# Edge phase rewritten on plain fp32 matmuls, with the attention factor and node index row kept in PSUM

A Trainium2 kernel in raw Bass, reviewed for correctness before it was run.

## The reference

~~~python
import numpy as np
import jax
import jax.numpy as jnp
def _softmax(x, axis=-1):
    return jax.nn.softmax(x, axis=axis)
def _gelu(x):
    return jax.nn.gelu(x, approximate=True)
def _silu(x):
    return jax.nn.silu(x)
def _sigmoid(x):
    return jax.nn.sigmoid(x)
def _layernorm(x, axis=-1, eps=1e-05):
    m = jnp.mean(x, axis=axis, keepdims=True)
    v = jnp.var(x, axis=axis, keepdims=True)
    return (x - m) / jnp.sqrt(v + eps)
def _scatter_add(tgt, idx, src, axis=0):
    return tgt.at[idx].add(src)
def _segment_sum(src, seg, n):
    return jax.ops.segment_sum(src, seg, n)
kernel_name = 'mk_gnn_ffn_d1_gnn_r8_59fa8b'
def setup_inputs(seed: int=0):
    np.random.seed(seed)
    _w = jnp.asarray
    def _rec_inputs():
        import jax
        import jax.numpy as jnp
        _gk = jax.random.key(seed)
        x = -0.0003713 + 1 * jax.random.normal(jax.random.fold_in(_gk, 1), (6250, 256), jnp.float32)
        src = jax.random.randint(jax.random.fold_in(_gk, 2), (200000,), 0, 6250, jnp.int32)
        dst = jnp.minimum((6250 * jax.random.uniform(jax.random.fold_in(_gk, 3), (200000,)) ** 2.0).astype(jnp.int32), 49999)
        _o = jnp.argsort(dst, stable=True)
        src = src[_o]
        dst = dst[_o]
        return (x, src, dst)
    x, src, dst = _rec_inputs()
    def _L0_gnn_setup():
        import jax, jax.numpy as jnp
        import numpy as np
        N, E, FIN, H, FO = (6250, 100000, 256, 8, 32)
        key = jax.random.key(seed)
        ks = jax.random.split(key, 7)
        node_features = jax.random.normal(ks[0], (N, FIN), dtype=jnp.float32)
        edge_index = jax.random.randint(ks[1], (2, E), 0, N, dtype=jnp.int32).astype(jnp.int64)
        Wp = jax.random.normal(ks[2], (H * FO, FIN), dtype=jnp.float32) * (1.0 / np.sqrt(FIN))
        a_src = jax.random.normal(ks[3], (1, H, FO), dtype=jnp.float32) * 0.1
        a_trg = jax.random.normal(ks[4], (1, H, FO), dtype=jnp.float32) * 0.1
        Wskip = jax.random.normal(ks[5], (H * FO, FIN), dtype=jnp.float32) * (1.0 / np.sqrt(FIN))
        bias = jnp.zeros((H * FO,), dtype=jnp.float32)
        return {'node_features': node_features, 'edge_index': edge_index, 'Wp': Wp, 'a_src': a_src, 'a_trg': a_trg, 'Wskip': Wskip, 'bias': bias}
    _L0_gnn_all = _L0_gnn_setup()
    _L0_gnn_in = {k: v for k, v in _L0_gnn_all.items() if k in ('Wp', 'a_src', 'a_trg', 'Wskip', 'bias')}
    del _L0_gnn_all
    def _L0_ffn_setup():
        import jax, jax.numpy as jnp
        import numpy as np
        TOP_K = 2
        LN_EPS = 1e-05
        key = jax.random.key(seed)
        ks = jax.random.split(key, 8)
        B, S, D, E, H = (16, 1024, 256, 8, 1024)
        x = jax.random.normal(ks[0], (B, S, D), dtype=jnp.float32)
        Wr = jax.random.normal(ks[1], (D, E), dtype=jnp.float32) * 0.1
        br = jnp.zeros((E,), dtype=jnp.float32)
        ln_g = jnp.ones((E, D), dtype=jnp.float32)
        ln_b = jnp.zeros((E, D), dtype=jnp.float32)
        W1 = jax.random.normal(ks[2], (E, D, H), dtype=jnp.float32) * (1.0 / np.sqrt(D))
        b1 = jnp.zeros((E, H), dtype=jnp.float32)
        W2 = jax.random.normal(ks[3], (E, H, D), dtype=jnp.float32) * (1.0 / np.sqrt(H))
        b2 = jnp.zeros((E, D), dtype=jnp.float32)
        return {'x': x, 'Wr': Wr, 'br': br, 'ln_g': ln_g, 'ln_b': ln_b, 'W1': W1, 'b1': b1, 'W2': W2, 'b2': b2}
    _L0_ffn_all = _L0_ffn_setup()
    _L0_ffn_in = {k: v for k, v in _L0_ffn_all.items() if k in ('Wr', 'br', 'ln_g', 'ln_b', 'W1', 'b1', 'W2', 'b2')}
    del _L0_ffn_all
    return {'x': x, 'src': src, 'dst': dst, 'L0_gnn_Wp': _L0_gnn_in['Wp'], 'L0_gnn_a_src': _L0_gnn_in['a_src'], 'L0_gnn_a_trg': _L0_gnn_in['a_trg'], 'L0_gnn_Wskip': _L0_gnn_in['Wskip'], 'L0_gnn_bias': _L0_gnn_in['bias'], 'L0_ffn_Wr': _L0_ffn_in['Wr'], 'L0_ffn_br': _L0_ffn_in['br'], 'L0_ffn_ln_g': _L0_ffn_in['ln_g'], 'L0_ffn_ln_b': _L0_ffn_in['ln_b'], 'L0_ffn_W1': _L0_ffn_in['W1'], 'L0_ffn_b1': _L0_ffn_in['b1'], 'L0_ffn_W2': _L0_ffn_in['W2'], 'L0_ffn_b2': _L0_ffn_in['b2']}
def reference(x, src, dst, L0_gnn_Wp, L0_gnn_a_src, L0_gnn_a_trg, L0_gnn_Wskip, L0_gnn_bias, L0_ffn_Wr, L0_ffn_br, L0_ffn_ln_g, L0_ffn_ln_b, L0_ffn_W1, L0_ffn_b1, L0_ffn_W2, L0_ffn_b2):
    import jax
    import jax.numpy as jnp
    def _L0_gnn_ref(node_features, edge_index, Wp, a_src, a_trg, Wskip, bias):
        import jax, jax.numpy as jnp
        import numpy as np
        N, E, FIN, H, FO = (6250, 100000, 256, 8, 32)
        x = node_features
        src, trg = (edge_index[0], edge_index[1])
        proj = (x @ Wp.T).reshape(-1, H, FO)
        scores_src = jnp.sum(proj * a_src, axis=-1)
        scores_trg = jnp.sum(proj * a_trg, axis=-1)
        s = scores_src[src] + scores_trg[trg]
        s = jax.nn.leaky_relu(s, negative_slope=0.2)
        s = s - jnp.max(s)
        exp_s = jnp.exp(s)
        denom = jax.ops.segment_sum(exp_s, trg, num_segments=N)
        attn = exp_s / (denom[trg] + 1e-16)
        weighted = proj[src] * attn[:, :, None]
        out = jax.ops.segment_sum(weighted, trg, num_segments=N)
        out = out + (x @ Wskip.T).reshape(-1, H, FO)
        out = out.reshape(-1, H * FO) + bias
        return jax.nn.elu(out)
    def _L0_ffn_ref(x, Wr, br, ln_g, ln_b, W1, b1, W2, b2):
        import jax, jax.numpy as jnp
        import numpy as np
        TOP_K = 2
        LN_EPS = 1e-05
        B, S, D = x.shape
        N = B * S
        xt = x.reshape(N, D)
        logits = xt @ Wr + br
        probs = jax.nn.softmax(logits, axis=-1)
        top_p, top_idx = jax.lax.top_k(probs, TOP_K)
        weights = top_p / top_p.sum(axis=-1, keepdims=True)
        mu = xt.mean(axis=-1, keepdims=True)
        var = ((xt - mu) ** 2).mean(axis=-1, keepdims=True)
        xn = (xt - mu) * jax.lax.rsqrt(var + LN_EPS)
        xe = xn[None, :, :] * ln_g[:, None, :] + ln_b[:, None, :]
        h = jax.nn.gelu(jnp.einsum('end,edh->enh', xe, W1) + b1[:, None, :], approximate=False)
        y = jnp.einsum('enh,ehd->end', h, W2) + b2[:, None, :]
        y_tok = jnp.transpose(y, (1, 0, 2))
        sel = jnp.take_along_axis(y_tok, top_idx[:, :, None], axis=1)
        out = (weights[:, :, None] * sel).sum(axis=1)
        return out.reshape(B, S, D)
    edge_index = jnp.stack([src, dst])
    x = x + _L0_gnn_ref(_layernorm(x, axis=-1), edge_index, L0_gnn_Wp, L0_gnn_a_src, L0_gnn_a_trg, L0_gnn_Wskip, L0_gnn_bias)
    x = x + _L0_ffn_ref(_layernorm(x, axis=-1)[None], L0_ffn_Wr, L0_ffn_br, L0_ffn_ln_g, L0_ffn_ln_b, L0_ffn_W1, L0_ffn_b1, L0_ffn_W2, L0_ffn_b2)[0]
    return x
_drawn_inputs = setup_inputs
def setup_inputs(seed=0):
    import zlib
    import numpy as np
    out = dict(_drawn_inputs(seed))
    spreads = {'L0_gnn_bias': (0.0, 0.1),
     'L0_ffn_br': (0.0, 0.1),
     'L0_ffn_ln_g': (1.0, 0.2),
     'L0_ffn_ln_b': (0.0, 0.1),
     'L0_ffn_b1': (0.0, 0.1),
     'L0_ffn_b2': (0.0, 0.1)}
    factors = {}
    for name, (base, spread) in spreads.items():
        noise = np.random.default_rng([zlib.crc32(name.encode()), seed]).standard_normal(out[name].shape)
        drawn = base * np.exp(spread * noise) if base else spread * noise
        out[name] = jnp.asarray(drawn.astype(out[name].dtype))
    for name, factor in factors.items():
        out[name] = (out[name] * factor).astype(out[name].dtype)
    return out
~~~

## The kernel before

This version passed the check below.

Parts that the change does not touch are left out, as marked.

~~~python
from contextlib import ExitStack
import concourse.bass as bass
from concourse import mybir
F32 = mybir.dt.float32
F32R = mybir.dt.float32r
BF16 = mybir.dt.bfloat16
I32 = mybir.dt.int32
U32 = mybir.dt.uint32
ALU = mybir.AluOpType
ACT = mybir.ActivationFunctionType
X = mybir.AxisListType.X
P = 128
N, D = 6250, 256
E = 200000
H, FO = 8, 32
NX, HID = 8, 1024
LN_EPS = 1e-5
SLOPE = 0.2
DEN_EPS = 1e-16
NP = 125
NT = N // NP
NODE_PARTS = (slice(0, 112), slice(112, NP))
KD = D // P
ROW = D + H
SUB = 128
SET, K = 3, 3
G = SET * K
DIV_BITS = 14
DIV_BY = -(-(1 << DIV_BITS) // G)
Q = 4
EROW = Q * SUB
ST = H + 2
NSUB = -(-E // SUB)
EC = -(-E // (P * EROW))
EFULL = E // EROW
ETAIL = E - EFULL * EROW
COLS = EC * P * Q
NO_NODE = 16384
BIG = 4096
BY_TABLE = "the chip's own tables hold it, clamped to this range"
TOK = 256
HALF = TOK // P
JH = HID // P
CAP = -(-(N + TOK) // TOK) * TOK
FILL = TOK
XROW = D + 1
# ... lines 47 to 52 left out
def gnn_ffn(nc, x, src, dst, Wp, a_src, a_trg, Wskip, bias, Wr, br, ln_g, ln_b, W1, b1, W2, b2, out):
    table = nc.dram_tensor("proj_table", (N, ROW), F32).ap()
    skip_rows = nc.dram_tensor("skip_rows", (N, D), F32).ap()
    xg = nc.dram_tensor("tokens_by_expert", (NX * CAP, XROW), F32).ap()
    y2 = nc.dram_tensor("results_by_token", (2 * N + P, D), F32).ap()
    with ExitStack() as ctx:
        def sb(name, shape, dt=F32):
            return ctx.enter_context(nc.sbuf_tensor(name, shape, dt))
        bank = [ctx.enter_context(nc.psum_tensor(f"bank{k}", [P, 512], F32)) for k in range(8)]
        m = dict(
            iota=sb("iota", [P, P]), iota_p=sb("iota_p", [P, 1]), ident=sb("ident", [P, P]),
            lower=sb("lower", [P, P]), ones=sb("ones", [P, P]), zero16=sb("zero16", [P, ROW], BF16),
            begun=ctx.enter_context(nc.semaphore("begun")), block_start=sb("block_start", [P, NT + 1]),
            cap_row=sb("cap_row", [P, NX]), ident_r=sb("ident_r", [P, P], F32R),
            st=sb("st", [NP, NT + 1, ST]), st_parts=sb("st_parts", [NP, NT + 1, 2, ST], F32R),
            acc=sb("acc", [NP, NT, ROW]), neg_bound=sb("neg_bound", [P, 1]),
            ln_eps=sb("ln_eps", [P, 1]), eps=sb("eps", [P, 1]),
            gaps=sb("gaps", [NP, NT]), warm=[sb(f"warm{k}", [P, 1]) for k in range(3)], weights=sb("weights", [NP, NT, 2]),
            result_row=sb("result_row", [NP, NT, 2]), counts=sb("counts", [1, NX, 4], I32),
            br=sb("br", [NP, NX]), wr=sb("wr", [P, KD, NX]),
        )
        with ExitStack() as edge_ctx:
            def esb(name, shape, dt=F32):
                return edge_ctx.enter_context(nc.sbuf_tensor(name, shape, dt))
# ... lines 77 to 84 left out
def edge_tables(nc, m, bank, src, dst):
    with ExitStack() as ctx:
        def sb(name, shape, dt=F32):
            return ctx.enter_context(nc.sbuf_tensor(name, shape, dt))
        def sem(name):
            return ctx.enter_context(nc.semaphore(name))
# ... lines 91 to 109 left out
        def _(pool):
            nc.gpsimd.iota(iota[:], [[1, P]], base=0, channel_multiplier=0,
                           allow_small_or_imprecise_dtypes=True).then_inc(iota_done, 1)
            nc.gpsimd.iota(m["iota_p"][:], [[0, 1]], base=0, channel_multiplier=1,
                           allow_small_or_imprecise_dtypes=True).then_inc(iota_done, 1)
            nc.gpsimd.iota(m["result_row"][:], [[2 * NP, NT], [1, 2]], base=0, channel_multiplier=2,
                           allow_small_or_imprecise_dtypes=True).then_inc(iota_done, 1)
            nc.gpsimd.iota(number[:], [[P * Q, EC], [1, Q]], base=1, channel_multiplier=Q,
                           allow_small_or_imprecise_dtypes=True).then_inc(iota_done, 1)
            nc.gpsimd.iota(starts[:], [[NP, NT]], base=0, channel_multiplier=0,
                           allow_small_or_imprecise_dtypes=True).then_inc(iota_done, 1)
        @block.sync
        def _(sp):
# ... lines 123 to 134 left out
        def _(dve):
# ... lines 136 to 142 left out
            nc.vector.memset(raw["src"][:, EC - 1, :], 0).then_inc(consts, 1)
            nc.vector.memset(m["ones"][:], 1.0).then_inc(m["begun"], 1)
            nc.vector.memset(m["zero16"][:], 0.0)
            nc.vector.memset(m["st"][:], 1.0)
            nc.vector.memset(m["ln_eps"][:], LN_EPS)
            dve.wait_ge(iota_done, 5)
            nc.vector.tensor_scalar(ident[:], iota[:], m["iota_p"][:], None, ALU.is_equal).then_inc(consts, 1)
            nc.vector.tensor_scalar(m["lower"][:], iota[:], m["iota_p"][:], None, ALU.is_gt).then_inc(consts, 1)
            nc.vector.tensor_scalar(m["ident_r"][:], iota[:], m["iota_p"][:], None, ALU.is_equal)
            nc.vector.memset(m["block_start"][:, NT:NT + 1], 0.0)
            nc.vector.tensor_copy(m["block_start"][:, 0:NT], starts[:]).then_inc(consts, 1)
            nc.vector.tensor_scalar(m["cap_row"][:], iota[:, 0:NX], float(CAP), None, ALU.mult).then_inc(consts, 1)
            dve.wait_ge(loaded, 16 * 6)
            for name in ("dst", "src"):
                nc.vector.tensor_copy(rows[name][:], raw[name][:]).then_inc(pe_input, 1)
            for c in range(EC):
                dve.wait_ge(turned, 2 * c + 1)
# ... lines 160 to 182 left out
            settle()
            nc.vector.tensor_reduce(best[:], scored[:], X, ALU.max).then_inc(pe_input, 1)
            dve.wait_ge(pe_step, 1)
            nc.vector.tensor_reduce(best_col[:], bank[4][0:2 * NT, 0:P], X, ALU.max).then_inc(pe_input, 1)
            dve.wait_ge(pe_step, 2)
            LAST, FIRST, LO, END, CNT, GE, GS, ZERO = range(8)
# ... lines 189 to 220 left out
        def _(pe):
            pe.wait_ge(consts, 3)
            for c in range(EC):
                for k, name in enumerate(("dst", "src")):
# ... lines 225 to 228 left out
                    for j in range(Q):
                        mm = nc.tensor.transpose(bank[2 * (c % 2) + k][:, j * P:(j + 1) * P],
                                                 rows[name][:, c, j * P:(j + 1) * P], ident[:])
                    mm.then_inc(turned, 1)
            pe.wait_ge(pe_input, 3)
            nc.tensor.transpose(bank[4][0:2 * NT, 0:P], best[:].rearrange("p a b -> p (a b)"),
                                ident[:]).then_inc(pe_step, 1)
            pe.wait_ge(pe_input, 4)
            nc.tensor.matmul(bank[5][0:1, 0:2 * NT], best_col[:], ident[0:2 * NT, 0:2 * NT],
                             start=True, stop=True).then_inc(pe_step, 1)
        @block.scalar
        def _(act):
# ... lines 241 to 244 left out
def node_phase(nc, m, bank, x, Wp, a_src, a_trg, Wskip, bias, Wr, br, table, skip_rows):
    with ExitStack() as ctx:
        def sb(name, shape, dt=F32):
            return ctx.enter_context(nc.sbuf_tensor(name, shape, dt))
        def sem(name):
            return ctx.enter_context(nc.semaphore(name))
        def sems(name, n=2):
            return [sem(f"{name}{k}") for k in range(n)]
        wp, wskip = sb("wp", [P, KD, D]), sb("wskip", [P, KD, D])
# ... lines 254 to 256 left out
        w_table, w_skip = sb("w_table", [P, KD, ROW]), sb("w_skip", [P, KD, ROW])
        xin, xn, xt = sb("xin", [NP, 2, D]), sb("xn", [NP, 2, D]), sb("xt", [P, 2, KD, NP])
        stats, mv = sb("stats", [NP, 2, 6]), sb("mv", [NP, 2, 2])
        std, rstd = sb("std", [NP, 2]), sb("rstd", [NP, 2])
        trow, srow = sb("trow", [NP, 2, ROW]), sb("srow", [NP, 2, D])
        maxima, top, bound = sb("maxima", [NP, 2, H]), sb("top", [P, 2]), sb("bound", [P, 2])
        begun, st_high = m["begun"], sem("st_high")
        w_loaded, heads_zero, heads = sem("w_loaded"), sem("heads_zero"), sem("heads")
        w_turned, w_ready, max_step, max_pe = sem("w_turned"), sem("w_ready"), sem("max_step"), sem("max_pe")
        x_loaded, norm_step, std_done, xn_ready = (sems(s) for s in ("x_loaded", "norm_step", "std_done", "xn_ready"))
        xt_psum, xt_ready, projected, trow_ready, srow_ready, dve_out = (sems(s) for s in (
            "xt_psum", "xt_ready", "projected", "trow_ready", "srow_ready", "dve_out"))
        trow_stored, srow_stored = sems("trow_stored"), sems("srow_stored")
        block = ctx.enter_context(nc.Block())
        LOADS = 7
        @block.sync
        def _(sp):
            sp.dma_start(wp[:], Wp.rearrange("(c p) d -> p c d", p=P)).then_inc(w_loaded, 16)
            sp.dma_start(wskip[:], Wskip.rearrange("(c p) d -> p c d", p=P)).then_inc(w_loaded, 16)
            with nc.allow_non_contiguous_dma(reason="256 words, once"):
                for k, a in enumerate((a_src, a_trg)):
                    sp.dma_start(a_cols[:, k, :], a.rearrange("o (c q) f -> (q f) (o c)", c=KD)).then_inc(w_loaded, 16)
            sp.dma_start(bias_b[:], bias.rearrange("(o d) -> o d", o=1).to_broadcast([NP, D])).then_inc(w_loaded, 16)
            sp.dma_start(m["wr"][:], Wr.rearrange("(k p) e -> p k e", p=P)).then_inc(w_loaded, 16)
            sp.dma_start(m["br"][:], br.rearrange("(o e) -> o e", o=1).to_broadcast([NP, NX])).then_inc(w_loaded, 16)
            with sp.Fori(0, NT // 2) as i:
                for u in range(2):
# ... lines 284 to 286 left out
        def _(dve):
# ... lines 288 to 297 left out
            for k in range(KD):
                dve.wait_ge(w_turned, k + 1)
                for w, b, s in ((w_table, 3 * k, 0), (w_skip, 3 * k + 1, H)):
                    nc.vector.tensor_copy(w[:, k, 0:D], bank[b][:, 0:D]).then_inc(w_ready, 1)
                    nc.vector.tensor_copy(w[:, k, D:ROW], bank[3 * k + 2][:, s:s + H]).then_inc(w_ready, 1)
            def normalize(i):
                for u in range(2):
                    dve.wait_ge(x_loaded[u], 16 * (i + 1))
                    nc.vector.bn_stats(stats[:, u, :], xin[:, u, :]).then_inc(norm_step[u], 1)
                    after = value_of(dve, 3 * i + 1)
                    dve.wait_ge(begun, 1)
                    dve.wait_ge(norm_step[u], after)
                    nc.vector.bn_aggr(mv[:, u, :], stats[:, u, :]).then_inc(norm_step[u], 1)
# ... lines 311 to 314 left out
                    nc.vector.tensor_scalar(xn[:, u, :], xin[:, u, :], mv[:, u, 0:1], rstd[:, u:u + 1],
                                            ALU.subtract, ALU.mult).then_inc(xn_ready[u], 1)
            def results(i):
                for u in range(2):
# ... lines 319 to 332 left out
            normalize(0)
            with dve.Fori(0, NT // 2 - 1) as i:
                normalize(i + 1)
                results(i)
            results(NT // 2 - 1)
            dve.wait_ge(dve_out[1], NT)
            nc.vector.tensor_copy(m["st_parts"][:, :, 0], m["st"][:]).then_inc(st_high, 1)
            dve.wait_ge(st_high, 1)
            nc.vector.tensor_tensor(m["st_parts"][:, :, 1], m["st"][:], m["st_parts"][:, :, 0].bitcast(F32), ALU.subtract)
            nc.vector.tensor_reduce(top[0:NP, :], maxima[:], X, ALU.max).then_inc(max_step, 1)
            dve.wait_ge(max_pe, 1)
            nc.vector.tensor_reduce(bound[0:2, 0:1], bank[6][0:2, 0:NP], X, ALU.max).then_inc(max_step, 1)
            dve.wait_ge(max_pe, 2)
            nc.vector.tensor_copy(bound[:, 1:2], bank[7][:, 0:1]).then_inc(max_step, 1)
            dve.wait_ge(max_step, 3)
            nc.vector.tensor_scalar(top[:, 0:1], bound[:, 1:2], SLOPE, None, ALU.mult).then_inc(max_step, 1)
            dve.wait_ge(max_step, 4)
            nc.vector.tensor_tensor(top[:, 1:2], top[:, 0:1], bound[:, 1:2], ALU.max).then_inc(max_step, 1)
# ... lines 351 to 353 left out
        def _(pe):
            pe.wait_ge(w_loaded, 16 * LOADS)
            for k in range(KD):
# ... lines 357 to 362 left out
                for c in range(KD):
                    mm = nc.tensor.matmul(bank[3 * k + 2][:, 0:2 * H], wp[:, c, at], a_heads[:, c, :],
                                          start=(c == 0), stop=(c == KD - 1))
                mm.then_inc(w_turned, 1)
            pe.wait_ge(w_ready, 4 * KD)
            def turn(i):
                for u in range(2):
                    pe.wait_ge(xn_ready[u], i + 1)
                    pe.wait_ge(xt_ready[u], i)
                    for k in range(KD):
                        mm = nc.tensor.transpose(bank[u][:, k * P:k * P + NP], xn[:, u, k * P:(k + 1) * P],
                                                 m["ident"][0:NP, 0:NP])
                    mm.then_inc(xt_psum[u], 1)
            def project(i):
                for u in range(2):
# ... lines 378 to 380 left out
                    for w, b in ((w_table, 2 + u), (w_skip, 4 + u)):
                        for k in range(KD):
                            mm = nc.tensor.matmul(bank[b][0:NP, 0:ROW], xt[:, u, k, :], w[:, k, :],
                                                  start=(k == 0), stop=(k == KD - 1))
                    mm.then_inc(projected[u], 1)
            turn(0)
            with pe.Fori(0, NT // 2 - 1) as i:
# ... lines 388 to 390 left out
            pe.wait_ge(max_step, 1)
            nc.tensor.transpose(bank[6][0:2, 0:NP], top[0:NP, :], m["ident"][0:NP, 0:NP]).then_inc(max_pe, 1)
            pe.wait_ge(max_step, 2)
            nc.tensor.matmul(bank[7][:, 0:1], m["ones"][0:2, :], bound[0:2, 0:1], start=True,
                             stop=True).then_inc(max_pe, 1)
        @block.scalar
        def _(act):
            act.wait_ge(begun, 1)
            nc.scalar.activation(m["warm"][1][:], m["ln_eps"][:], ACT.Sqrt)
            def deviations(i):
# ... lines 401 to 409 left out
            def results(i, u):
# ... lines 411 to 413 left out
                act.wait_ge(dve_out[u], 2 * i)
                nc.scalar.copy(trow[:, u, :], bank[2 + u][0:NP, 0:ROW]).then_inc(trow_ready[u], 1)
            def store(i, u):
                t = 2 * i + u
# ... lines 418 to 437 left out
def edge_phase(nc, m, bank, table):
    with ExitStack() as ctx:
        def sb(name, shape, dt=F32):
            return ctx.enter_context(nc.sbuf_tensor(name, shape, dt))
        def sem(name):
            return ctx.enter_context(nc.semaphore(name))
        def sems(*names):
            return [[sem(f"{name}{k}") for k in range(K)] for name in names]
        def tiles(name, shape, dt=F32):
            return [sb(f"{name}{k}", shape, dt) for k in range(K)]
        idx, rows = tiles("idx", [P, SET], I32), tiles("rows", [P, SET, ROW])
        onehot, onehot_t = tiles("onehot", [P, SET, NP], F32R), tiles("onehot_t", [NP, SET * P], F32R)
        half_score, raw_score, score = (tiles(name, [P, SET, H]) for name in ("half_score", "raw_score", "score"))
        weighed = tiles("weighed", [P, SET, ROW])
        high, low = tiles("high", [P, SET, ROW], F32R), tiles("low", [P, SET, ROW], F32R)
        masked, runmax = tiles("masked", [P, SET, H]), tiles("runmax", [P, SET, H])
        top, peak = sb("edge_top", [P, K + 1]), sb("peak", [1, 1])
        acc_bank, turn_bank = bank[0], bank[1:1 + K]
        z = [b[:, 0:SET * 2 * ST].rearrange("p (s h) -> p s h", s=SET) for b in bank[1 + K:1 + 2 * K]]
        idx_ready, gathered, onehot_ready, turned, turn_copied, z_ready = sems(
            "idx_ready", "gathered", "onehot_ready", "turned", "turn_copied", "z_ready")
        half_added, added, scored, weight_ready, rounded = sems("half_added", "added", "scored", "weight_ready", "rounded")
        weighed_done, max_done, low_done, sum_done = sems(
            "weighed_done", "max_done", "low_done", "sum_done")
        begun = m["begun"]
        block_summed, acc_done = sem("block_summed"), sem("acc_done")
        peak_dve = sem("peak_dve")
        block = ctx.enter_context(nc.Block())
        def over_steps(engine, b, body):
            _, (lo, first, last, next_lo) = nc.values_load_multi_w_load_instructions(
# ... lines 468 to 480 left out
        def _(pool):
            def gather(s, *_):
                now = value_of(pool, s)
                for k in range(K):
                    pool.wait_ge(begun, 1)
                    pool.wait_ge(idx_ready[k], now)
                    pool.wait_ge(weighed_done[k], now)
                    for i in range(SET):
                        nc.gpsimd.indirect_dma_start(
# ... lines 490 to 496 left out
                    gather(s)
        @block.tensor
        def _(pe):
            def turn(k, s):
                pe.wait_ge(onehot_ready[k], s)
                for i in range(SET):
                    mm = nc.tensor.matmul(turn_bank[k][0:NP, i * P:(i + 1) * P], onehot[k][:, i, :],
                                          m["ident_r"][:], start=True, stop=True)
                mm.then_inc(turned[k], 1)
            def target_scores(k, s, b):
                pe.wait_ge(turn_copied[k], s)
                pe.wait_ge(max_done[k], 2 * s)
                for i in range(SET):
                    mm = nc.tensor.matmul(z[k][:, i, :], onehot_t[k][:, i * P:(i + 1) * P],
                                          m["st_parts"][:, bass.ds(b, 1)].rearrange("p a c h -> p (a c h)"),
                                          start=True, stop=True)
                mm.then_inc(z_ready[k], 1)
            def sum_high(k, s):
                pe.wait_ge(rounded[k], s)
                for i in range(SET):
                    nc.tensor.matmul(acc_bank[0:NP, 0:ROW], onehot[k][:, i, :], high[k][:, i, :],
                                     start=False, stop=False, skip_group_check=True)
            def sum_low(k, s):
                pe.wait_ge(low_done[k], s + 1)
                for i in range(SET):
                    mm = nc.tensor.matmul(acc_bank[0:NP, 0:ROW], onehot[k][:, i, :], low[k][:, i, :],
                                          start=False, stop=False, skip_group_check=True)
                mm.then_inc(sum_done[k], 1)
            def body(s, col, next_col, next_b, b):
                turn(2, s)
                sum_high(0, s)
                target_scores(2, s, b)
                sum_low(0, s)
                sum_high(1, s)
                turn(0, s + 1)
                sum_low(1, s)
                target_scores(0, s + 1, next_b)
                sum_high(2, s)
                turn(1, s + 1)
                sum_low(2, s)
                target_scores(1, s + 1, next_b)
            for k in range(K):
                pe.sem_inc(sum_done[k], 1)
            for k in range(2):
                turn(k, 1)
                target_scores(k, 1, 0)
            with pe.Fori(0, NT) as b:
                pe.wait_ge(acc_done, b + 1)
                nc.tensor.matmul(acc_bank[0:NP, 0:ROW], m["zero16"][:, 0:NP], m["zero16"][:], start=True,
                                 stop=False, skip_group_check=True)
                over_steps(pe, b, lambda s, col, next_col, next_b: body(s, col, next_col, next_b, b))
                nc.tensor.matmul(acc_bank[0:NP, 0:ROW], m["zero16"][:, 0:NP], m["zero16"][:], start=False,
                                 stop=True, skip_group_check=True).then_inc(block_summed, 1)
            pe.wait_ge(peak_dve, K + 1)
            nc.tensor.transpose(bank[7][0:1, 0:P], top[:, K:K + 1], m["ident"][:]).then_inc(block_summed, 1)
            pe.wait_ge(peak_dve, K + 2)
            nc.tensor.matmul(bank[7][:, P:P + 1], m["ones"][0:1, :], peak[:], start=True, stop=True).then_inc(block_summed, 1)
        @block.vector
        def _(dve):
            def compare(k, s, col, b):
                dve.wait_ge(sum_done[k], s)
                shape = [P, SET, NP]
                nc.vector.scalar_tensor_tensor(
                    onehot[k][:], m["iota"][:, 0:NP].unsqueeze(1).to_broadcast(shape),
                    m["block_start"][:, bass.ds(b, 1)],
                    m["dst_tab"][:, bass.ds(col + k * SET, SET)].unsqueeze(2).to_broadcast(shape),
                    ALU.add, ALU.is_equal).then_inc(onehot_ready[k], 1)
            def add(k, s):
                dve.wait_ge(z_ready[k], s)
                dve.wait_ge(gathered[k], 16 * SET * s)
                nc.vector.tensor_tensor(half_score[k][:], rows[k][:, :, D:ROW], z[k][:, :, 0:H], ALU.add
                                        ).then_inc(half_added[k], 1)
                dve.wait_ge(half_added[k], s)
                nc.vector.tensor_tensor(raw_score[k][:], half_score[k][:], z[k][:, :, ST:ST + H], ALU.add
                                        ).then_inc(added[k], 1)
                dve.wait_ge(added[k], s)
                nc.vector.scalar_tensor_tensor(score[k][:], raw_score[k][:], SLOPE, raw_score[k][:],
                                               ALU.mult, ALU.max).then_inc(scored[k], 1)
            def weigh(k, s):
                dve.wait_ge(weight_ready[k], s)
                shape = [P, SET, H, FO]
                nc.vector.tensor_tensor(
                    weighed[k][:, :, 0:D].rearrange("p s (h f) -> p s h f", h=H),
                    rows[k][:, :, 0:D].rearrange("p s (h f) -> p s h f", h=H),
                    weighed[k][:, :, D:ROW].unsqueeze(3).to_broadcast(shape), ALU.mult).then_inc(weighed_done[k], 1)
            def largest(k, s):
                nc.vector.tensor_tensor(masked[k][:], weighed[k][:, :, D:ROW],
                                        z[k][:, :, H:H + 1].to_broadcast([P, SET, H]), ALU.mult
                                        ).then_inc(max_done[k], 1)
                dve.wait_ge(max_done[k], 2 * s + 1)
                nc.vector.tensor_tensor(runmax[k][:], runmax[k][:], masked[k][:], ALU.max).then_inc(max_done[k], 1)
            def remainder(k, s):
                dve.wait_ge(rounded[k], s)
                nc.vector.tensor_tensor(low[k][:], weighed[k][:], high[k][:].bitcast(F32), ALU.subtract
                                        ).then_inc(low_done[k], 1)
            def body(s, col, next_col, next_b, b):
                add(0, s)
                weigh(0, s)
                compare(2, s, col, b)
                add(1, s)
                largest(0, s)
                remainder(0, s)
                weigh(1, s)
                add(2, s)
                largest(1, s)
                remainder(1, s)
                compare(0, s + 1, next_col, next_b)
                weigh(2, s)
                largest(2, s)
                compare(1, s + 1, next_col, next_b)
                remainder(2, s)
            for k in range(K):
                for used in (weighed_done, max_done, low_done):
                    dve.sem_inc(used[k], 1)
                nc.vector.memset(runmax[k][:], 0.0).then_inc(max_done[k], 1)
            _, (lo,) = nc.values_load_multi_w_load_instructions(
                m["ranges"][0:1, 0, 0:1], engines=[dve.engine], min_val=0, max_val=NSUB)
            for k in range(2):
                compare(k, 1, lo, 0)
            with dve.Fori(0, NT) as b:
                over_steps(dve, b, lambda s, col, next_col, next_b: body(s, col, next_col, next_b, b))
            dve.wait_ge(block_summed, NT)
            for k in range(K):
                nc.vector.tensor_reduce(top[:, k:k + 1], runmax[k][:].rearrange("p s h -> p (s h)"), X, ALU.max
                                        ).then_inc(peak_dve, 1)
            dve.wait_ge(peak_dve, K)
            nc.vector.tensor_reduce(top[:, K:K + 1], top[:, 0:K], X, ALU.max).then_inc(peak_dve, 1)
            dve.wait_ge(block_summed, NT + 1)
            nc.vector.tensor_reduce(peak[:], bank[7][0:1, 0:P], X, ALU.max).then_inc(peak_dve, 1)
            dve.wait_ge(block_summed, NT + 2)
            nc.vector.tensor_scalar(m["eps"][:], bank[7][:, P:P + 1], DEN_EPS, None, ALU.mult)
        @block.scalar
        def _(act):
            def indices(k, s, col):
                nc.scalar.copy(idx[k][:], m["src_tab"][:, bass.ds(col + k * SET, SET)]).then_inc(idx_ready[k], 1)
            def copy_turned(k, s):
                act.wait_ge(turned[k], s)
                nc.scalar.copy(onehot_t[k][:], turn_bank[k][0:NP, 0:SET * P]).then_inc(turn_copied[k], 1)
            def exponentials(k, s):
                act.wait_ge(scored[k], s)
                act.wait_ge(low_done[k], s)
                nc.scalar.activation(weighed[k][:, :, D:ROW], score[k][:], ACT.Exp, bias=m["neg_bound"][:]
                                     ).then_inc(weight_ready[k], 1)
            def round_off(k, s):
                act.wait_ge(weighed_done[k], s + 1)
                act.wait_ge(sum_done[k], s)
                nc.scalar.copy(high[k][:], weighed[k][:]).then_inc(rounded[k], 1)
            def body(s, col, next_col, next_b, b):
                exponentials(0, s)
                indices(0, s + 1, next_col)
                round_off(0, s)
                exponentials(1, s)
                indices(1, s + 1, next_col)
                copy_turned(2, s)
                round_off(1, s)
                exponentials(2, s)
                indices(2, s + 1, next_col)
                copy_turned(0, s + 1)
                round_off(2, s)
                copy_turned(1, s + 1)
            act.sem_inc(acc_done, 1)
            nc.scalar.activation(m["warm"][0][:], m["neg_bound"][:], ACT.Exp)
            _, (lo,) = nc.values_load_multi_w_load_instructions(
                m["ranges"][0:1, 0, 0:1], engines=[act.engine], min_val=0, max_val=NSUB)
            for k in range(K):
# ... lines 662 to 669 left out
def route_phase(nc, m, bank, x, skip_rows, xg):
    with ExitStack() as ctx:
        def sb(name, shape, dt=F32):
            return ctx.enter_context(nc.sbuf_tensor(name, shape, dt))
        def sem(name):
            return ctx.enter_context(nc.semaphore(name))
        def sems(name, n=2):
            return [sem(f"{name}{k}") for k in range(n)]
        xin, skin = sb("r_xin", [NP, 2, D]), sb("r_skin", [NP, 2, D])
# ... lines 679 to 704 left out
        PAIRS = NT // 2
        MEANS = 2 + PAIRS
        @block.sync
        def _(sp):
            def pair(rows, i):
                return rows[bass.ds(i * 2 * NP, 2 * NP), :].rearrange("(u p) d -> p u d", u=2)
            with sp.Fori(0, PAIRS) as i:
# ... lines 712 to 724 left out
        def _(dve):
# ... lines 726 to 737 left out
            RES_STEPS = 7
            with dve.Fori(0, PAIRS) as i:
                steps = [0]
                def step(ins):
                    steps[0] += 1
                    ins.then_inc(res_step, 1)
                def settle(constant=None):
                    count = value_of(dve, steps[0] + i * RES_STEPS)
                    if constant is not None:
# ... lines 747 to 756 left out
                settle()
                nc.vector.tensor_scalar(low[:], att[:], 0.0, None, ALU.min).then_inc(low_ready, 1)
                dve.wait_ge(ex_ready, i + 1)
                step(nc.vector.scalar_tensor_tensor(att[:], att[:], 0.0, ex[:], ALU.max, ALU.add))
# ... lines 761 to 763 left out
                after = value_of(dve, i + 1)
                dve.wait_ge(begun, 1)
                dve.wait_ge(x_used, after)
                for u in range(2):
# ... lines 768 to 772 left out
                settle()
                nc.vector.tensor_copy(mv[:, bass.ds(2 * i, 2), :], mv_pair[:]).then_inc(norm_dve, 1)
                assert steps[0] == RES_STEPS, steps[0]
            dve.wait_ge(norm_act, 1)
            nc.vector.reciprocal(rstd1[:], std1[:]).then_inc(norm_dve, 1)
            dve.wait_ge(norm_dve, MEANS + 1)
            nc.vector.tensor_tensor(var2[:], rstd1[:], rstd1[:], ALU.mult).then_inc(norm_dve, 1)
            dve.wait_ge(norm_dve, MEANS + 2)
            nc.vector.tensor_tensor(var2[:], var2[:], mv[:, :, 1], ALU.mult).then_inc(norm_dve, 1)
            dve.wait_ge(norm_act, 2)
            nc.vector.reciprocal(rstd2[:], std2[:]).then_inc(norm_dve, 1)
            dve.wait_ge(norm_dve, MEANS + 4)
            nc.vector.tensor_tensor(rstd12[:], rstd1[:], rstd2[:], ALU.mult).then_inc(norm_dve, 1)
            dve.wait_ge(norm_dve, MEANS + 5)
            PER = 14
            def x1_of(t):
                return m["acc"][:, bass.ds(t, 1), 0:D].rearrange("p a d -> p (a d)")
            def first_norm(i):
                for u in range(2):
                    t = 2 * i + u
                    dve.wait_ge(xlt_psum[u], i)
                    nc.vector.tensor_scalar(xl[:, u, :], x1_of(t), m_v(mv, t)[:, 0:1], rstd1[:, bass.ds(t, 1)],
                                            ALU.subtract, ALU.mult).then_inc(xl_ready[u], 1)
            def route(i, more):
                done = [0]
                def step(ins):
                    done[0] += 1
                    ins.then_inc(dve_step, 1)
                def settle(constant=None):
                    count = value_of(dve, done[0] + i * PER)
                    if constant is not None:
# ... lines 804 to 836 left out
                for u in range(2):
# ... lines 838 to 845 left out
                    nc.vector.tensor_scalar(xn[:, u, 0, 0:D], x1_of(t), m_v(mv, t)[:, 0:1], rstd12[:, bass.ds(t, 1)],
                                            ALU.subtract, ALU.mult).then_inc(xn_first[u], 1)
                assert done[0] == PER, done[0]
            first_norm(0)
# ... lines 850 to 860 left out
            CNT, UP, TILES, GE, GS, ZERO = range(6)
# ... lines 862 to 878 left out
        def _(act):
            with act.Fori(0, PAIRS) as i:
                act.wait_ge(low_ready, i + 1)
                nc.scalar.activation(ex[:], low[:], ACT.Exp).then_inc(ex_ready, 1)
            act.wait_ge(norm_dve, MEANS)
            nc.scalar.activation(std1[:], mv[:, :, 1], ACT.Sqrt, bias=m["ln_eps"][0:NP, :]).then_inc(norm_act, 1)
            act.wait_ge(norm_dve, MEANS + 3)
            nc.scalar.activation(std2[:], var2[:], ACT.Sqrt, bias=m["ln_eps"][0:NP, :]).then_inc(norm_act, 1)
            def copy_turned(i):
                for u in range(2):
# ... lines 889 to 891 left out
            def second_copy(i):
                for u in range(2):
                    act.wait_ge(xn_first[u], i + 1)
                    nc.scalar.copy(xn[:, u, 1, 0:D], xn[:, u, 0, 0:D]).then_inc(xn_ready[u], 1)
            copy_turned(0)
            with act.Fori(0, PAIRS - 1) as i:
# ... lines 898 to 900 left out
            act.wait_ge(count_ready, 1)
            nc.scalar.activation(m["gaps"][:], m["gaps"][:], ACT.Exp).then_inc(norm_act, 1)
        @block.tensor
        def _(pe):
            def logits_of(i):
                for u in range(2):
                    pe.wait_ge(xl_ready[u], i + 1)
                    for k in range(KD):
                        mm = nc.tensor.transpose(bank[u][:, k * P:k * P + NP], xl[:, u, k * P:(k + 1) * P],
                                                 m["ident"][0:NP, 0:NP])
                    mm.then_inc(xlt_psum[u], 1)
                for u in range(2):
                    pe.wait_ge(xlt_ready[u], i + 1)
# ... lines 914 to 948 left out
def expert_phase(nc, m, bank, xg, y2, ln_g, ln_b, W1, b1, W2, b2):
    with ExitStack() as ctx:
        def sb(name, shape, dt=F32):
            return ctx.enter_context(nc.sbuf_tensor(name, shape, dt))
        def sem(name):
            return ctx.enter_context(nc.semaphore(name))
# ... lines 955 to 969 left out
        HB = len(h_bank)
# ... lines 971 to 976 left out
        W_LOADS = 6
        XT_STEPS = KD * HALF + 2
# ... lines 979 to 1169 left out
def combine_phase(nc, m, y2, out):
    with ExitStack() as ctx:
        def sb(name, shape, dt=F32):
            return ctx.enter_context(nc.sbuf_tensor(name, shape, dt))
        def sems(name, n=2):
            return [ctx.enter_context(nc.semaphore(f"{name}{k}")) for k in range(n)]
        C = 5
        CHUNKS = NT // C
# ... lines 1178 to 1217 left out
_INS = ['x', 'src', 'dst', 'L0_gnn_Wp', 'L0_gnn_a_src', 'L0_gnn_a_trg', 'L0_gnn_Wskip', 'L0_gnn_bias',
        'L0_ffn_Wr', 'L0_ffn_br', 'L0_ffn_ln_g', 'L0_ffn_ln_b', 'L0_ffn_W1', 'L0_ffn_b1', 'L0_ffn_W2', 'L0_ffn_b2']
def kernel(**inputs):
# ... lines 1221 to 1226 left out
    for name in _INS:
        a = _np.ascontiguousarray(inputs[name])
        arrays[f"in_{name}_dram"] = a
        args.append(nc.dram_tensor(f"in_{name}_dram", a.shape, _mybir.dt.from_np(a.dtype), kind="ExternalInput").ap())
    args.append(nc.dram_tensor("out_0_dram", (N, D), _mybir.dt.float32, kind="ExternalOutput").ap())
# ... lines 1232 to 1235 left out
~~~

## The change

The edge phase drops the float32r high/low split and feeds one-hot and weighted rows to TensorE as plain fp32. This removes the rounding copy, the remainder subtraction and the second add of the target score. The exponential is written twice: once into spare columns of the score bank, for the weighting multiply, and once into `weighed`, for the denominator. The node index row also moves to PSUM, so the two large VectorE instructions take one of their inputs from PSUM instead of SBUF.

~~~diff
--- before.py
+++ after.py
@@ -62,10 +62,10 @@
         m = dict(
             iota=sb("iota", [P, P]), iota_p=sb("iota_p", [P, 1]), ident=sb("ident", [P, P]),
             lower=sb("lower", [P, P]), ones=sb("ones", [P, P]), zero16=sb("zero16", [P, ROW], BF16),
             begun=ctx.enter_context(nc.semaphore("begun")), block_start=sb("block_start", [P, NT + 1]),
-            cap_row=sb("cap_row", [P, NX]), ident_r=sb("ident_r", [P, P], F32R),
-            st=sb("st", [NP, NT + 1, ST]), st_parts=sb("st_parts", [NP, NT + 1, 2, ST], F32R),
+            cap_row=sb("cap_row", [P, NX]),
+            st=sb("st", [NP, NT + 1, ST]),
             acc=sb("acc", [NP, NT, ROW]), neg_bound=sb("neg_bound", [P, 1]),
             ln_eps=sb("ln_eps", [P, 1]), eps=sb("eps", [P, 1]),
             gaps=sb("gaps", [NP, NT]), warm=[sb(f"warm{k}", [P, 1]) for k in range(3)], weights=sb("weights", [NP, NT, 2]),
             result_row=sb("result_row", [NP, NT, 2]), counts=sb("counts", [1, NX, 4], I32),
@@ -147,9 +147,8 @@
             nc.vector.memset(m["ln_eps"][:], LN_EPS)
             dve.wait_ge(iota_done, 5)
             nc.vector.tensor_scalar(ident[:], iota[:], m["iota_p"][:], None, ALU.is_equal).then_inc(consts, 1)
             nc.vector.tensor_scalar(m["lower"][:], iota[:], m["iota_p"][:], None, ALU.is_gt).then_inc(consts, 1)
-            nc.vector.tensor_scalar(m["ident_r"][:], iota[:], m["iota_p"][:], None, ALU.is_equal)
             nc.vector.memset(m["block_start"][:, NT:NT + 1], 0.0)
             nc.vector.tensor_copy(m["block_start"][:, 0:NT], starts[:]).then_inc(consts, 1)
             nc.vector.tensor_scalar(m["cap_row"][:], iota[:, 0:NX], float(CAP), None, ALU.mult).then_inc(consts, 1)
             dve.wait_ge(loaded, 16 * 6)
@@ -259,9 +258,9 @@
         stats, mv = sb("stats", [NP, 2, 6]), sb("mv", [NP, 2, 2])
         std, rstd = sb("std", [NP, 2]), sb("rstd", [NP, 2])
         trow, srow = sb("trow", [NP, 2, ROW]), sb("srow", [NP, 2, D])
         maxima, top, bound = sb("maxima", [NP, 2, H]), sb("top", [P, 2]), sb("bound", [P, 2])
-        begun, st_high = m["begun"], sem("st_high")
+        begun = m["begun"]
         w_loaded, heads_zero, heads = sem("w_loaded"), sem("heads_zero"), sem("heads")
         w_turned, w_ready, max_step, max_pe = sem("w_turned"), sem("w_ready"), sem("max_step"), sem("max_pe")
         x_loaded, norm_step, std_done, xn_ready = (sems(s) for s in ("x_loaded", "norm_step", "std_done", "xn_ready"))
         xt_psum, xt_ready, projected, trow_ready, srow_ready, dve_out = (sems(s) for s in (
@@ -335,11 +334,8 @@
                 normalize(i + 1)
                 results(i)
             results(NT // 2 - 1)
             dve.wait_ge(dve_out[1], NT)
-            nc.vector.tensor_copy(m["st_parts"][:, :, 0], m["st"][:]).then_inc(st_high, 1)
-            dve.wait_ge(st_high, 1)
-            nc.vector.tensor_tensor(m["st_parts"][:, :, 1], m["st"][:], m["st_parts"][:, :, 0].bitcast(F32), ALU.subtract)
             nc.vector.tensor_reduce(top[0:NP, :], maxima[:], X, ALU.max).then_inc(max_step, 1)
             dve.wait_ge(max_pe, 1)
             nc.vector.tensor_reduce(bound[0:2, 0:1], bank[6][0:2, 0:NP], X, ALU.max).then_inc(max_step, 1)
             dve.wait_ge(max_pe, 2)
@@ -445,21 +441,21 @@
             return [[sem(f"{name}{k}") for k in range(K)] for name in names]
         def tiles(name, shape, dt=F32):
             return [sb(f"{name}{k}", shape, dt) for k in range(K)]
         idx, rows = tiles("idx", [P, SET], I32), tiles("rows", [P, SET, ROW])
-        onehot, onehot_t = tiles("onehot", [P, SET, NP], F32R), tiles("onehot_t", [NP, SET * P], F32R)
-        half_score, raw_score, score = (tiles(name, [P, SET, H]) for name in ("half_score", "raw_score", "score"))
+        onehot, onehot_t = tiles("onehot", [P, SET, NP]), tiles("onehot_t", [NP, SET * P])
+        raw_score, score = (tiles(name, [P, SET, H]) for name in ("raw_score", "score"))
         weighed = tiles("weighed", [P, SET, ROW])
-        high, low = tiles("high", [P, SET, ROW], F32R), tiles("low", [P, SET, ROW], F32R)
         masked, runmax = tiles("masked", [P, SET, H]), tiles("runmax", [P, SET, H])
         top, peak = sb("edge_top", [P, K + 1]), sb("peak", [1, 1])
         acc_bank, turn_bank = bank[0], bank[1:1 + K]
-        z = [b[:, 0:SET * 2 * ST].rearrange("p (s h) -> p s h", s=SET) for b in bank[1 + K:1 + 2 * K]]
+        z = [b[:, 0:SET * ST].rearrange("p (s h) -> p s h", s=SET) for b in bank[1 + K:1 + 2 * K]]
+        factor = [b[:, 256:256 + SET * H].rearrange("p (s h) -> p s h", s=SET) for b in bank[1 + K:1 + 2 * K]]
+        node_row = bank[1 + 2 * K][:, 0:NP]
         idx_ready, gathered, onehot_ready, turned, turn_copied, z_ready = sems(
             "idx_ready", "gathered", "onehot_ready", "turned", "turn_copied", "z_ready")
-        half_added, added, scored, weight_ready, rounded = sems("half_added", "added", "scored", "weight_ready", "rounded")
-        weighed_done, max_done, low_done, sum_done = sems(
-            "weighed_done", "max_done", "low_done", "sum_done")
+        added, scored, factor_ready, weight_ready = sems("added", "scored", "factor_ready", "weight_ready")
+        weighed_done, max_done, sum_done = sems("weighed_done", "max_done", "sum_done")
         begun = m["begun"]
         block_summed, acc_done = sem("block_summed"), sem("acc_done")
         peak_dve = sem("peak_dve")
         block = ctx.enter_context(nc.Block())
@@ -499,42 +495,35 @@
         def _(pe):
             def turn(k, s):
                 pe.wait_ge(onehot_ready[k], s)
                 for i in range(SET):
-                    mm = nc.tensor.matmul(turn_bank[k][0:NP, i * P:(i + 1) * P], onehot[k][:, i, :],
-                                          m["ident_r"][:], start=True, stop=True)
+                    mm = nc.tensor.transpose(turn_bank[k][0:NP, i * P:(i + 1) * P], onehot[k][:, i, :],
+                                             m["ident"][:])
                 mm.then_inc(turned[k], 1)
             def target_scores(k, s, b):
                 pe.wait_ge(turn_copied[k], s)
                 pe.wait_ge(max_done[k], 2 * s)
                 for i in range(SET):
                     mm = nc.tensor.matmul(z[k][:, i, :], onehot_t[k][:, i * P:(i + 1) * P],
-                                          m["st_parts"][:, bass.ds(b, 1)].rearrange("p a c h -> p (a c h)"),
+                                          m["st"][:, bass.ds(b, 1)].rearrange("p a h -> p (a h)"),
                                           start=True, stop=True)
                 mm.then_inc(z_ready[k], 1)
-            def sum_high(k, s):
-                pe.wait_ge(rounded[k], s)
+            def sums(k, s):
+                pe.wait_ge(weight_ready[k], s)
+                pe.wait_ge(weighed_done[k], s + 1)
                 for i in range(SET):
-                    nc.tensor.matmul(acc_bank[0:NP, 0:ROW], onehot[k][:, i, :], high[k][:, i, :],
-                                     start=False, stop=False, skip_group_check=True)
-            def sum_low(k, s):
-                pe.wait_ge(low_done[k], s + 1)
-                for i in range(SET):
-                    mm = nc.tensor.matmul(acc_bank[0:NP, 0:ROW], onehot[k][:, i, :], low[k][:, i, :],
+                    mm = nc.tensor.matmul(acc_bank[0:NP, 0:ROW], onehot[k][:, i, :], weighed[k][:, i, :],
                                           start=False, stop=False, skip_group_check=True)
                 mm.then_inc(sum_done[k], 1)
             def body(s, col, next_col, next_b, b):
                 turn(2, s)
-                sum_high(0, s)
+                sums(0, s)
                 target_scores(2, s, b)
-                sum_low(0, s)
-                sum_high(1, s)
                 turn(0, s + 1)
-                sum_low(1, s)
+                sums(1, s)
                 target_scores(0, s + 1, next_b)
-                sum_high(2, s)
                 turn(1, s + 1)
-                sum_low(2, s)
+                sums(2, s)
                 target_scores(1, s + 1, next_b)
             for k in range(K):
                 pe.sem_inc(sum_done[k], 1)
             for k in range(2):
@@ -546,70 +535,63 @@
                                  stop=False, skip_group_check=True)
                 over_steps(pe, b, lambda s, col, next_col, next_b: body(s, col, next_col, next_b, b))
                 nc.tensor.matmul(acc_bank[0:NP, 0:ROW], m["zero16"][:, 0:NP], m["zero16"][:], start=False,
                                  stop=True, skip_group_check=True).then_inc(block_summed, 1)
-            pe.wait_ge(peak_dve, K + 1)
+            pe.wait_ge(peak_dve, K + 2)
             nc.tensor.transpose(bank[7][0:1, 0:P], top[:, K:K + 1], m["ident"][:]).then_inc(block_summed, 1)
-            pe.wait_ge(peak_dve, K + 2)
+            pe.wait_ge(peak_dve, K + 3)
             nc.tensor.matmul(bank[7][:, P:P + 1], m["ones"][0:1, :], peak[:], start=True, stop=True).then_inc(block_summed, 1)
         @block.vector
         def _(dve):
             def compare(k, s, col, b):
                 dve.wait_ge(sum_done[k], s)
                 shape = [P, SET, NP]
                 nc.vector.scalar_tensor_tensor(
-                    onehot[k][:], m["iota"][:, 0:NP].unsqueeze(1).to_broadcast(shape),
+                    onehot[k][:], node_row.unsqueeze(1).to_broadcast(shape),
                     m["block_start"][:, bass.ds(b, 1)],
                     m["dst_tab"][:, bass.ds(col + k * SET, SET)].unsqueeze(2).to_broadcast(shape),
                     ALU.add, ALU.is_equal).then_inc(onehot_ready[k], 1)
             def add(k, s):
                 dve.wait_ge(z_ready[k], s)
                 dve.wait_ge(gathered[k], 16 * SET * s)
-                nc.vector.tensor_tensor(half_score[k][:], rows[k][:, :, D:ROW], z[k][:, :, 0:H], ALU.add
-                                        ).then_inc(half_added[k], 1)
-                dve.wait_ge(half_added[k], s)
-                nc.vector.tensor_tensor(raw_score[k][:], half_score[k][:], z[k][:, :, ST:ST + H], ALU.add
+                nc.vector.tensor_tensor(raw_score[k][:], rows[k][:, :, D:ROW], z[k][:, :, 0:H], ALU.add
                                         ).then_inc(added[k], 1)
                 dve.wait_ge(added[k], s)
                 nc.vector.scalar_tensor_tensor(score[k][:], raw_score[k][:], SLOPE, raw_score[k][:],
                                                ALU.mult, ALU.max).then_inc(scored[k], 1)
             def weigh(k, s):
-                dve.wait_ge(weight_ready[k], s)
+                dve.wait_ge(factor_ready[k], s)
                 shape = [P, SET, H, FO]
                 nc.vector.tensor_tensor(
                     weighed[k][:, :, 0:D].rearrange("p s (h f) -> p s h f", h=H),
                     rows[k][:, :, 0:D].rearrange("p s (h f) -> p s h f", h=H),
-                    weighed[k][:, :, D:ROW].unsqueeze(3).to_broadcast(shape), ALU.mult).then_inc(weighed_done[k], 1)
+                    factor[k].unsqueeze(3).to_broadcast(shape), ALU.mult).then_inc(weighed_done[k], 1)
             def largest(k, s):
+                dve.wait_ge(weight_ready[k], s)
                 nc.vector.tensor_tensor(masked[k][:], weighed[k][:, :, D:ROW],
                                         z[k][:, :, H:H + 1].to_broadcast([P, SET, H]), ALU.mult
                                         ).then_inc(max_done[k], 1)
                 dve.wait_ge(max_done[k], 2 * s + 1)
                 nc.vector.tensor_tensor(runmax[k][:], runmax[k][:], masked[k][:], ALU.max).then_inc(max_done[k], 1)
-            def remainder(k, s):
-                dve.wait_ge(rounded[k], s)
-                nc.vector.tensor_tensor(low[k][:], weighed[k][:], high[k][:].bitcast(F32), ALU.subtract
-                                        ).then_inc(low_done[k], 1)
             def body(s, col, next_col, next_b, b):
                 add(0, s)
                 weigh(0, s)
                 compare(2, s, col, b)
                 add(1, s)
                 largest(0, s)
-                remainder(0, s)
                 weigh(1, s)
                 add(2, s)
                 largest(1, s)
-                remainder(1, s)
                 compare(0, s + 1, next_col, next_b)
                 weigh(2, s)
                 largest(2, s)
                 compare(1, s + 1, next_col, next_b)
-                remainder(2, s)
             for k in range(K):
-                for used in (weighed_done, max_done, low_done):
+                for used in (weighed_done, max_done):
                     dve.sem_inc(used[k], 1)
                 nc.vector.memset(runmax[k][:], 0.0).then_inc(max_done[k], 1)
+            nc.vector.tensor_copy(node_row, m["iota"][:, 0:NP]).then_inc(peak_dve, 1)
+            dve.wait_ge(peak_dve, 1)
             _, (lo,) = nc.values_load_multi_w_load_instructions(
                 m["ranges"][0:1, 0, 0:1], engines=[dve.engine], min_val=0, max_val=NSUB)
             for k in range(2):
                 compare(k, 1, lo, 0)
@@ -618,9 +600,9 @@
             dve.wait_ge(block_summed, NT)
             for k in range(K):
                 nc.vector.tensor_reduce(top[:, k:k + 1], runmax[k][:].rearrange("p s h -> p (s h)"), X, ALU.max
                                         ).then_inc(peak_dve, 1)
-            dve.wait_ge(peak_dve, K)
+            dve.wait_ge(peak_dve, K + 1)
             nc.vector.tensor_reduce(top[:, K:K + 1], top[:, 0:K], X, ALU.max).then_inc(peak_dve, 1)
             dve.wait_ge(block_summed, NT + 1)
             nc.vector.tensor_reduce(peak[:], bank[7][0:1, 0:P], X, ALU.max).then_inc(peak_dve, 1)
             dve.wait_ge(block_summed, NT + 2)
@@ -633,27 +615,23 @@
                 act.wait_ge(turned[k], s)
                 nc.scalar.copy(onehot_t[k][:], turn_bank[k][0:NP, 0:SET * P]).then_inc(turn_copied[k], 1)
             def exponentials(k, s):
                 act.wait_ge(scored[k], s)
-                act.wait_ge(low_done[k], s)
+                act.wait_ge(max_done[k], 2 * s)
+                act.wait_ge(sum_done[k], s)
+                nc.scalar.activation(factor[k], score[k][:], ACT.Exp, bias=m["neg_bound"][:]
+                                     ).then_inc(factor_ready[k], 1)
                 nc.scalar.activation(weighed[k][:, :, D:ROW], score[k][:], ACT.Exp, bias=m["neg_bound"][:]
                                      ).then_inc(weight_ready[k], 1)
-            def round_off(k, s):
-                act.wait_ge(weighed_done[k], s + 1)
-                act.wait_ge(sum_done[k], s)
-                nc.scalar.copy(high[k][:], weighed[k][:]).then_inc(rounded[k], 1)
             def body(s, col, next_col, next_b, b):
                 exponentials(0, s)
                 indices(0, s + 1, next_col)
-                round_off(0, s)
                 exponentials(1, s)
                 indices(1, s + 1, next_col)
                 copy_turned(2, s)
-                round_off(1, s)
                 exponentials(2, s)
                 indices(2, s + 1, next_col)
                 copy_turned(0, s + 1)
-                round_off(2, s)
                 copy_turned(1, s + 1)
             act.sem_inc(acc_done, 1)
             nc.scalar.activation(m["warm"][0][:], m["neg_bound"][:], ACT.Exp)
             _, (lo,) = nc.values_load_multi_w_load_instructions(
~~~

## The check

The check is the build for the chip, then a run in the instruction-level simulator with its race detector on. The run must end, and the outputs must be finite and agree with the reference within bounds. The ways it can end:

A. it passes
B. a data race: two accesses to the same memory (SBUF, PSUM or DRAM) that nothing orders, a PSUM bank conflict among them
C. a semaphore race: a wait that different increments can meet, or an increment or clear that is not ordered with a wait and can change what the wait sees
D. deadlock or hang: instructions wait on each other for ever, whether the build finds the cycle, the simulator stops, or the run times out
E. NaN or inf turns up in an output or on the way
F. wrong values: finite, but they differ from the reference by more than the check allows
G. a read of memory that was never written or still holds another tile's data, or an access out of bounds
H. the build refuses the kernel: no space, an operand or instruction that the hardware rules do not allow, or a check of the builder such as low-precision accumulation
I. the chip stops the program with an error

## The review, before the run

**Banks 4 to 6 (`z[k]`, `factor[k]`), the new sharing.** `z` covers columns 0–29 and `factor` 256–279 of one 2 KiB bank. TensorE, ScalarE and VectorE all touch that bank, so disjoint columns do not help; the Trainium skill's PSUM page counts collisions per bank and quadrant. One trip of set `k` runs as follows:
- `target_scores(k, s)` waits `max_done[k] >= 2*s`. That count starts at 2 and `largest` adds 2, so `largest(k, s-1)` has finished.
- `add` waits `z_ready`.
- The `factor` write waits `scored[k] >= s`, so the `z` read is over. `max_done[k] >= 2*s` covers the previous trip's readers.
- `weigh` waits `factor_ready`.
- `largest` waits `weight_ready` and comes after `weigh` on VectorE.
- The next `target_scores` waits for that `largest`.

The accesses are fully serial. `start=True` clears bits and not data, and `factor` is rewritten on every trip.

**Bank 7 (`node_row`).** It is written once and followed by `dve.wait_ge(peak_dve, 1)`. Only `compare` reads it in the loop. The closing transpose overwrites it after `peak_dve >= K + 2`, which follows every `compare`. Counts: copy 1, three reduces 4 = K+1, final reduce 5 = K+2, peak 6 = K+3. All waits moved by one to match.

**`weighed`.** ScalarE writes D:ROW after `sum_done[k] >= s` and `max_done[k] >= 2*s`, so both old readers are done. VectorE writes 0:D after `factor_ready`, which inherits the `sum_done` wait. `sums` waits both `weight_ready >= s` and `weighed_done >= s+1`. `weigh` may overlap the second `activation`. Their bytes are disjoint but interleaved by row, so only a coarse detector would object.

**`score`.** Both activations are done before `add(k, s+1)`, because `largest(k, s)` waits `weight_ready`.

**`onehot`, `onehot_t`, `turn_bank`, `idx`, `rows`.**
- `compare(k, s+1)` waits `sum_done >= s+1`, and `turn` precedes `sums` on TensorE.
- `copy_turned` follows an `exponentials` whose `scored` wait implies the older `target_scores` finished.
- `target_scores(k, s)` waits `turn_copied` before the next `turn`.
- `idx` is freed by `scored`, which implies `gathered`.
- `rows` is freed by `weighed_done`.

**Final `runmax` reduce.** `remainder(2, s)` used to carry completion to `block_summed`. Now `turn(1, s+1)` waits on `compare(1, s+1)`, issued after `largest(2, s)`, and precedes `block_summed`. The order survives.

**Deadlock.** In one step, `compare(2, s)` needs `sums(2, s-1)`. `turn(2, s)` then leads to `sums(0, s)`. `copy_turned(2, s)` needs `turn(2, s)` and `exponentials(1, s)`, which needs `add(1, s)`. `target_scores(2, s)` releases `add(2, s)`, then `compare(0, s+1)`, `turn(0, s+1)`, `sums(1, s)`, `compare(1, s+1)`, `turn(1, s+1)` and `sums(2, s)`. There is no cycle. On the first trip `sum_done` = 1, `max_done` = 2 and `weighed_done` = 1, which satisfies s = 1.

**Node phase tail.** With `st_high` gone, the `maxima` reduce rests on `dve.wait_ge(dve_out[1], NT)`, two increments over 25 trips. The increments are in omitted lines. `st` is read in the next block, including row NT, which the memset filled.

**Hardware rules.** `compare`, `weigh`, `add` and `largest` each take one PSUM tensor. ScalarE writes fp32 to PSUM. Transposes are fp32 to fp32, [128,125] to [125,128]. `sums` outputs 264 columns, within the 512 limit. SBUF and semaphore use shrink. `ident_r` and `st_parts` have no other visible user.

**Numerics.** One-hot products in fp32 are at least as accurate as the split. The accumulator is still opened by the `zero16` matmul with `start=True` over 125 rows, which covers all four quadrants. Edges outside the block keep a finite weight times zero.

**Least trust:** the bank shared by `z` and `factor`, then the omitted lines behind `dve_out`.

A 0.86, B 0.06, C 0.01, D 0.02, E 0.005, F 0.015, G 0.01, H 0.015, I 0.005

Forecast: A

## The result

The version passed the check. It also gave the right result on a Trainium2 chip.

## Why

The version passed the check and gave the right result on the chip. No failing version is shown, so every "would have" below is not run.

**The `weighed` tile with two writers.** VectorE writes columns 0:D in `weigh`, and ScalarE writes D:ROW in the second `activation`. Because `weigh` now waits only for `factor_ready`, `weighed_done` no longer says that D:ROW is written. Two new lines make up for that: `pe.wait_ge(weight_ready[k], s)` in `sums` and `dve.wait_ge(weight_ready[k], s)` in `largest`. Keeping only the `weighed_done` wait in `sums` would have let TensorE read D:ROW of set 0 with nothing ordering it after ScalarE's write; sets 1 and 2 would still have had the `turn` before `sums`, which follows a `compare` issued after `largest`. The two writes themselves may overlap in time, but they touch different bytes of each row.

**Reuse of `weighed`.** `act.wait_ge(sum_done[k], s)` holds the next write until `sums(k, s-1)` has read the tile, and `act.wait_ge(max_done[k], 2 * s)` covers `largest(k, s-1)`. Both are also implied by the chain behind `scored`: `compare(k, s)` waits `sum_done[k] >= s` and `target_scores(k, s)` waits `max_done[k] >= 2*s`. They are a second guard.

**Banks 4 to 6.** `z` (columns 0–29) and `factor` (256–279) share a bank, so TensorE, ScalarE and VectorE must take turns.
- `scored` follows the `z` read in `add`, so the `factor` write comes after it.
- `factor_ready` comes before the read in `weigh`.
- `sums(k, s)` waits `weighed_done[k] >= s+1` and stands before `target_scores(k, s+1)` in TensorE's order, so the `factor` read is over before the bank is written again.
- `max_done[k] >= 2*(s+1)` covers the `z` read in `largest`.

The second `activation` does not touch PSUM. The `start=True` matmuls clear written-bits and not data, and `factor` is rewritten on every trip before it is read.

**Bank 7 and `peak_dve`.** The copy of the node row adds one increment, so every later count moves: copy 1, three reduces 4, final reduce 5, peak 6. The waits became K+1 = 4, K+2 = 5 and K+3 = 6. Had TensorE kept K+1, it could have transposed `top[:, K:K + 1]` before the last reduce wrote that column. The transpose also overwrites partition 0 of `node_row`, and its wait places it after the last `compare`.

**Removed waits.** `low_done` and `rounded` are gone at both ends. The starting values still fit trip 1: `sum_done` is 1, `max_done` is 2 (one `sem_inc`, one memset) and `weighed_done` is 1.

**Final `runmax` reduce.** `block_summed` still follows `turn(1, s+1)`, which waits on `compare(1, s+1)`, issued after `largest(2, s)` on VectorE. For set 2 this rests on VectorE finishing its instructions in order. The detector accepted it.

**Numbers.** Both exponentials take the same `score`, bias and function, so numerator and denominator use matching weights. `node_row` holds whole numbers below 125, exact in fp32.

**Not settled.** The margin against the reference is not shown. Parts of `over_steps` and of the block loop are left out, so the order there rests on the pass.

## On a chip

The check counts a PSUM bank conflict among its data races, and the version passed with three engines sharing banks 4 to 6; the Trainium skill's page "PSUM — Partial Sum Buffer" says a collision on one bank and quadrant ends in error 1004 and can return wrong data. Here the code's waits order those accesses, and the chip run gave the right result; that run does not cover other inputs or show any speed gain.

## The review in hindsight

The forecast was right. What decided it was treating `z` and `factor` as one bank and walking set k through a whole trip: "The accesses are fully serial." Recounting `peak_dve` as 1, 4, 5, 6 closed another new hazard.

Two steps were thinner than they read. "The order survives", on `runmax`, names no wait on `max_done[2]`; it assumes that VectorE's `compare(1, s+1)` finishes after `largest(2, s)`. That premise should have been stated. The bank walk also relied on `largest` following `weigh` on VectorE, although `sums` gives an explicit order: it waits `weighed_done[k] >= s+1` and stands before `target_scores(k, s+1)` on TensorE.

The overlap of `weigh` with the second `activation` was left to the detector's granularity, and the pass shows that it was accepted.

## What to carry to other kernels

When one producer is split into two, list every consumer and check that it waits for each half it reads; here `sums` and `largest` needed `weight_ready` once `weigh` had moved to `factor_ready`. When spare columns of a PSUM bank take new data, order all engines by bank and not by column. When an increment is put in front of a counted semaphore, shift every later wait by the same amount. When an instruction is deleted, look for orders that could lean on its completion and check that another path carries them, as `compare(1, s+1)` does for the final `runmax` reduce now that `remainder(2, s)` is gone.
